# A change to a kernel

A Trainium2 kernel in raw Bass. Each change is traced through the code before it is run; then its result is given, and at the end why.

## The inputs

From the reference program:

~~~python
kernel_name = 'mk_perceiver_d1_seqx_r2_9a9650'
~~~

The reference program's inputs, by name, type and shape:

~~~text
x: float32 [16, 64, 512]
ctx_768: float32 [16, 1601, 384]
L0_xattn_ln1_g: float32 [512]
L0_xattn_ln1_b: float32 [512]
L0_xattn_ln2_g: float32 [384]
L0_xattn_ln2_b: float32 [384]
L0_xattn_Wq: float32 [512, 512]
L0_xattn_bq: float32 [512]
L0_xattn_Wk: float32 [384, 512]
L0_xattn_bk: float32 [512]
L0_xattn_Wv: float32 [384, 512]
L0_xattn_bv: float32 [512]
L0_xattn_Wo: float32 [512, 512]
L0_xattn_bo: float32 [512]
L0_attn_Wq: float32 [512, 512]
L0_attn_bq: float32 [512]
L0_attn_Wk: float32 [512, 512]
L0_attn_bk: float32 [512]
L0_attn_Wv: float32 [512, 512]
L0_attn_bv: float32 [512]
L0_attn_Wo: float32 [512, 512]
L0_attn_bo: float32 [512]
L0_attn_rel_emb: float32 [1023, 32]
L0_ffn_W1: float32 [2048, 512]
L0_ffn_b1: float32 [2048]
L0_ffn_W2: float32 [512, 2048]
L0_ffn_b2: float32 [512]
~~~

## The kernel

This version passes the check below. Parts that the changes do not touch are left out, as marked.

~~~python
from contextlib import ExitStack
import concourse.bass as bass
from concourse import mybir
F32 = mybir.dt.float32
F16 = mybir.dt.float16
BF16 = mybir.dt.bfloat16
ALU = mybir.AluOpType
ACT = mybir.ActivationFunctionType
AX = mybir.AxisListType
P = 128
def build_program(nc, A, out):
    B, L, D = A["x"].shape
    _, S, DC = A["ctx_768"].shape
    E = A["L0_xattn_Wq_turned"].shape[0]
    ROWS = B * L
    NT = ROWS // P
    KD, KC, KE = D // P, DC // P, E // P
    FT = S // P
    TAIL = S - FT * P
    NJ = FT + 1
    NP = B // 2
    CH = 4
# ... lines 23 to 28 stand in the diff
    WARM = 40
    LF = 2
    SMALL_AT = 6
# ... lines 32 to 34 left out
    with ctx:
        def sb(name, shape, dt=F32):
            return ctx.enter_context(nc.sbuf_tensor(name, shape, dt))
        def sem(name):
            return ctx.enter_context(nc.semaphore(name))
        bank = [ctx.enter_context(nc.psum_tensor(f"bank{i}", [P, 512], F32)) for i in range(2)]
        s_ps = ctx.enter_context(nc.psum_tensor("s_ps", [P, 2048], F32))
        scores_ps = [s_ps[:, 0:1024], s_ps[:, 1024:2048]]
        u_ps = ctx.enter_context(nc.psum_tensor("u_ps", [P, 512], F32))
        max_ps = ctx.enter_context(nc.psum_tensor("max_ps", [P, 512], F32))
        ones_f = sb("ones_f", [P, P])
        ident_f = sb("ident_f", [P, P])
# ... lines 47 to 50 left out
        for key, n in (("xattn_ln1_g", KD), ("xattn_ln1_b", KD), ("xattn_bq", KE), ("xattn_bk", KE),
                       ("xattn_ln2_g", KC), ("xattn_ln2_b", KC), ("xattn_bv", KE), ("attn_bq", KD),
                       ("attn_bk", KD), ("ffn_b1", A["L0_ffn_W1_turned"].shape[1] // P)):
# ... lines 54 to 70 left out
        area = sb("area", [P, AREA // 4])
        def carve(at, shape, dt=F32):
            size = 1
            for n in shape[1:]:
                size *= n
            size *= mybir.dt.size(dt)
            assert at % 4 == 0 and at + size <= AREA, (at, size)
            v = area[0:shape[0], at // 4:(at + size + 3) // 4]
            v = v if dt == F32 else v.bitcast(dt)
            if len(shape) > 2:
                letters = "abcde"[:len(shape) - 1]
                v = v.rearrange(f"p ({' '.join(letters)}) -> p {' '.join(letters)}", **{l: n for l, n in zip(letters[1:], shape[2:])})
            return v, at + (size + 3) // 4 * 4
        at = 0
        xwo, at = carve(at, [P, KE, D])
        wvT, at = carve(at, [P, KE, DC])
        wqT, at = carve(at, [P, KE, D])
        wkT, at = carve(at, [P, KE, DC + 1])
        wqk, at = carve(at, [P, KD, DC + 1])
# ... lines 90 to 92 left out
        products, _ = carve(free, [P, D])
        xwvo, at = carve(at, [P, KC, D])
# ... lines 95 to 98 left out
        abv, _ = carve(at, [P, D])
        xvo_bias, at = carve(at, [P, D])
        F = A["L0_ffn_W1_turned"].shape[1]
        KF = F // P
        H = D // A["L0_attn_rel_emb_turned"].shape[0]
        DH = D // H
        HC = P // DH
        HP = H // 2
        REL = 2 * L
        MAXP = (A["L0_attn_rel_emb_turned"].shape[1] + 1) // 2
        rows16, at = carve(at, [P, 5, H])
        relT, at = carve(at, [P, REL])
        xbo, at = carve(at, [P, D])
        abo, at = carve(at, [P, D])
        fb2, at = carve(at, [P, D])
        small, at = carve(at, [P, 80])
        DENSE_BIG = at
        WPIECE = 4 * F // 4
        wsum_raw, _ = carve(0, [P, 4, WPIECE])
        def pair(shape, dt=F32):
            nonlocal at
            v0, at = carve(at, shape, dt)
            v1, at = carve(at, shape, dt)
            return [v0, v1]
        a_sb, at = carve(at, [P, KC, ROWS])
        raw = pair([P, 2, NJ, DC])
        y, free = carve(at - 2 * NJ * DC * 4, [P, NT, D])
        padded, free = carve(free, [P, KE, 32])
        part_rows, free = carve(free, [P, 512])
        assert free <= at
        xT = pair([P, 2, KC, CH * P])
        yw, _ = carve(at - 2 * KC * CH * P * 4, [P, D])
        pb, at = carve(at, [P, NK])
        NS = 2 * NJ
        st = pair([P, NS, 6])
        mv = pair([P, NS, 2])
        ve = pair([P, NS])
        rs = pair([P, NS])
        negmu = pair([P, NS])
        mx, at = carve(at, [P, NCH])
        mone, at = carve(at, [P, 1])
        mq, at = carve(at, [P, 1])
        ebias, at = carve(at, [P, 1])
# ... lines 142 to 147 stand in the diff
        awq, at = carve(at, [P, KD, D])
        awk, at = carve(at, [P, KD, D])
        awv, at = carve(at, [P, KD, D])
        awo, at = carve(at, [P, KD, D])
        cnat, at = carve(at, [P, DC])
        assert at <= DENSE_KEPT
        at = DENSE_BIG
        w1T, at = carve(at, [P, KD, F], F16)
        w2T, at = carve(at, [P, KF, D], F16)
        wraw = pair([P, WPIECE])
        ln2_mv, at = carve(at, [P, NT, 2])
        ln2_r, at = carve(at, [P, NT])
        yn, at = carve(at, [P, D])
        yT, at = carve(at, [P, KD, P])
        q2T, at = carve(at, [P, KD, P])
        k2T, at = carve(at, [P, KD, P])
        v2, at = carve(at, [P, 2, D // 2])
        gs, at = carve(at, [P, H, REL])
        rsk, at = carve(at, [P, H, L])
        ssb, at = carve(at, [P, H, L])
        psb, at = carve(at, [P, H, L])
        ptT, at = carve(at, [P, HP, P])
        ctxT, at = carve(at, [P, KD, P])
        zn, at = carve(at, [P, D])
        zh, at = carve(at, [P, KD, P], F16)
        zl, at = carve(at, [P, KD, P], F16)
        xb2, at = carve(at, [P, D])
        xc, at = carve(at, [P, D])
        wraw += [carve(at + i * WPIECE * 4, [P, WPIECE])[0] for i in range(2)]
        gf, at = carve(at, [P, KF, P])
        gh, at = carve(at, [P, KF, P], F16)
        gl, at = carve(at, [P, KF, P], F16)
        ot, _ = carve(at, [P, D])
        wneg, at = carve(at, [P, WPIECE], F16)
# ... lines 182 to 186 left out
        skew = nc.dram_tensor("skew", (P, H * REL), F32, kind="Internal").ap()
        ws, wr, ww = bank[0], bank[1], max_ps
        hbank = [s_ps[:, 512 * i:512 * (i + 1)] for i in range(HC)]
        gbank = [scores_ps[1][:, 0:512], scores_ps[1][:, 512:1024]]
        names = []
# ... lines 192 to 204 stand in the diff
                    "y_ready y_turned yT_taken").split()
        names += ("q_ps q_taken k_ps k_taken v_ps v_taken relative_ps relative_taken skew_stored skew_loaded").split()
        names += ("att_scores_ps clip_done radd_done rowmax_done rowsub_done rowexp_done rowsum_done row_scale_step "
                    "probs_ready probs_turned probs_taken values_ps values_taken att_out_ps att_out_taken ln2_stats "
                    "ln2_moments ln2_var ln2_rstd z_ready residual2_ready").split()
        names += ("z_turned z_high_ready z_low_ready hidden_ps gelu_done gelu_high_ready gelu_low_ready0 "
# ... lines 211 to 216 stand in the diff
        ctx_in = A["ctx_768"]
        tb = [s_ps[:, 512 * i:512 * (i + 1)] for i in range(4)]
        xb3 = [bank[0], bank[1], max_ps]
# ... lines 220 to 226 stand in the diff
        FBANK = [wr, ww, wr, ww]
        W_BUF = [0, 1, 2, 3, 0, 1, 0, 1]
        W_AFTER = {4: 0, 5: 1, 6: 4, 7: 5}
        NW = 8
# ... lines 231 to 234 left out
        def at_least(eng, semaphore, value):
            if not (isinstance(value, int) and value <= 0):
                eng.wait_ge(semaphore, value)
        def stat_at(u, j):
            return 4 * (j // 2) + 2 * u + j % 2 if j < FT else 2 * FT + u
        POOL_NORMS = 3 * (NB - 1) + 2
        def tiles_of(b):
# ... lines 242 to 248 stand in the diff
        out_rows = out.rearrange("b l d -> (b l) d")
        def rows(t):
            return slice(t * P, (t + 1) * P) if isinstance(t, int) else bass.ds(t * P, P)
# ... lines 252 to 258 left out
        def _(sp):
            sp.dma_start(wkT[:, :, 0:DC], A["L0_xattn_Wk_turned"].rearrange("(c p) d -> p c d", p=P)).then_inc(s["wkT_loaded"], 16)
            sp.dma_start(wqT[:, :, :], A["L0_xattn_Wq_turned"].rearrange("(c p) d -> p c d", p=P)).then_inc(s["wqT_loaded"], 16)
            sp.dma_start(vec[:, :], A["columns"]).then_inc(s["vec_loaded"], 16)
            sp.dma_start(ln2_b, A["L0_xattn_ln2_b"].partition_broadcast(P)).then_inc(s["rows_b_loaded"], 16)
            sp.dma_start(ln1_b, A["L0_xattn_ln1_b"].partition_broadcast(P)).then_inc(s["rows_b_loaded"], 16)
            for t in range(NT):
                sp.dma_start(x_sb[:, t, :], A["x"].rearrange("b l d -> (b l) d")[t * P:(t + 1) * P, :]).then_inc(x_loaded[t // (NT // 2)], 16)
            def load_pair(p, k):
                b = p % 2
                for u in range(2):
                    if 2 * k < FT:
                        full = ctx_in[2 * p + u, 0:FT * P, :].rearrange("(p j) d -> p j d", j=FT)
                        sp.dma_start(raw[b][:, u, 2 * k:2 * k + 2, :], full[:, 2 * k:2 * k + 2, :]).then_inc(raw_loaded[b][k], 16)
                    else:
                        sp.dma_start(raw[b][0:TAIL, u, FT, :], ctx_in[2 * p + u, FT * P:S, :]).then_inc(raw_loaded[b][k], 16)
# ... lines 275 to 288 stand in the diff
                src = w_piece(i)
                sp.dma_start(wsum_raw[:, i % 4, :].rearrange("p (c e) -> p c e", c=src.shape[1]), src).then_inc(wsum_loaded[i % 4], 16)
            sp.wait_ge(s["a_ready"], 2 * KC)
            sp.wait_ge(s["xvo_ps"], XVO_ROW + 1)
            for i in range(4):
                load_for_sum(i)
# ... lines 295 to 307 stand in the diff
            def load_w(i):
                if i in W_AFTER:
                    sp.wait_ge(s["ternary_done"], W_AFTER[i] + 1)
                src = w_piece(i)
                sp.dma_start(wraw[W_BUF[i]].rearrange("p (c e) -> p c e", c=src.shape[1]), src).then_inc(wraw_loaded[W_BUF[i]], 16)
            sp.wait_ge(s["tile_weighted"], NJ * (NP - 1))
            load_w(0)
            load_w(1)
            sp.wait_ge(s["chunk_scored"], NCH * NP)
# ... lines 317 to 322 stand in the diff
                             half.partition_broadcast(L)).then_inc(s["abv_loaded"], 16)
            load_w(4)
            load_w(5)
            def skew_store(t):
                at_least(sp, s["radd_done"], t)
                sp.wait_ge(s["relative_taken"], HC * (t + 1))
                sp.dma_start(skew, gs.rearrange("p h r -> p (h r)")).then_inc(s["skew_stored"], 16)
            def skew_load(t):
                sp.wait_ge(s["skew_stored"], 16 * (t + 1))
                for v in range(2):
                    src = bass.AP(tensor=skew.tensor, offset=v * L * H * REL + L - 1, ap=[[H * REL - 1, L], [REL, H], [1, L]])
                    sp.dma_start(rsk[v * L:(v + 1) * L, :, :], src).then_inc(s["skew_loaded"], 16)
            def store(t):
                wait_alone(sp, s["out_ready"], t + 1)
                sp.dma_start(out_rows[rows(t), :], ot).then_inc(s["stored"], 16)
# ... lines 338 to 347 left out
            sp.wait_ge(s["stored"], 16 * NT)
        @block.gpsimd
        def _(pool):
            pool.memset(ones_f[:, :], 1.0).then_inc(s["consts_ready"], 1)
# ... lines 352 to 356 left out
            for i in range(2):
                sl = slice(NT // 2 * i, NT // 2 * (i + 1))
                pool.wait_ge(s["ln_var"], i + 1)
                pool.tensor_tensor(ln_r[:, sl], ln_ve[:, sl], minus_half[:, 0:NT // 2], ALU.pow).then_inc(s["ln_rstd"], 1)
            def rstd(p, g):
                b, n = p % 2, 4 if g < NB - 1 else 2
                sl = slice(4 * g, 4 * g + n)
                pool.wait_ge(s["var_ready"], NB * p + g + 1)
                pool.tensor_tensor(rs[b][:, sl], ve[b][:, sl], minus_half[:, 0:n], ALU.pow).then_inc(s["rstd_ready"], 1)
                pool.wait_ge(s["negmu_ready"], NB * p + g + 1)
                pool.wait_ge(s["rstd_ready"], NB * p + g + 1)
            def norm(p, j, u):
                b, i, m = p % 2, stat_at(u, j), P if j < FT else TAIL
                pool.tensor_scalar(raw[b][0:m, u, j, :], raw[b][0:m, u, j, :], negmu[b][0:m, i:i + 1], rs[b][0:m, i:i + 1],
# ... lines 371 to 377 stand in the diff
                    pool.wait_ge(s["x_biased"], 1)
                    for t in (2 * (p - 3), 2 * (p - 3) + 1):
                        pool.tensor_tensor(x_sb[:, t, :], x_sb[:, t, :], xbo, ALU.add).then_inc(s["x_biased"], 1)
            for p in range(NP):
# ... lines 382 to 393 left out
            def dense(t, proj, att, ffn):
                if proj:
                    pw(VE1, RS1, t, "ln1_var", "ln1_rstd")
                if att:
                    pool.wait_ge(s["ln2_var"], t)
# ... lines 399 to 404 stand in the diff
        @block.scalar
        def _(act):
            act.wait_ge(s["vec_loaded"], 16)
            for c in range(KD):
                act.wait_ge(s["query_weights_ps"], c + 1)
                act.activation(wqk[:, c, :], tb[c][:, 0:DC + 1], ACT.Identity, bias=0.0, scale=col("xattn_ln1_g", c)).then_inc(s["query_weights_out"], 1)
            def rows_out(h):
                for t in range(NT // 2 * h, NT // 2 * (h + 1)):
                    act.wait_ge(s["xT_ready"], t + 1)
                    act.copy(yT_all[:, :, t * P:(t + 1) * P], xb3[t % 3][:, :].rearrange("p (c r) -> p c r", c=KD)).then_inc(s["yT_out"], 1)
            def xvo_out(i, src):
                act.wait_ge(s["xvo_ps"], i + 1)
                if i < XVO_ROW:
                    if i == 0:
                        act.wait_ge(s["sv_ready"], 1)
                    act.activation(xwvo[:, i, :], src[:, :], ACT.Identity, bias=0.0, scale=col("xattn_ln2_g", i)).then_inc(s["xvo_taken"], 1)
                else:
                    act.copy(xvo_bias, src[:, :]).then_inc(s["xvo_taken"], 1)
            act.wait_ge(s["part_rows_ps"], 1)
            act.copy(part_rows[:, 0:DC + 1], u_ps[:, 0:DC + 1]).then_inc(s["part_rows_out"], 1)
            rows_out(0)
            act.wait_ge(s["query_weights_ps"], KD + 2)
            act.copy(u_const[:, :], u_ps[:, 8:8 + KC]).then_inc(s["query_weights_out"], 1)
            act.copy(c_const[:, :], u_ps[:, 16:17]).then_inc(s["query_weights_out"], 1)
            rows_out(1)
            def magnitude(i, half):
                if half == 0:
                    act.wait_ge(wsum_loaded[i % 4], 16 * (i // 4 + 1))
# ... lines 433 to 447 stand in the diff
                           (s_ps[:, CH * P:FT * P], slice(CH * P, FT * P)))[part]
                act.activation(pb[:, sl], src, ACT.Exp, bias=ebias[:, :], scale=1.0,
                               accum_out=zs[:, part:part + 1]).then_inc(s["exp_done"], 1)
            def pt_out(q, g):
                n = min(CH, NJ - CH * g)
# ... lines 453 to 457 left out
                act.copy(pT[0:m, o:o + n, :], max_ps[0:m, 0:n * P].rearrange("p (s k) -> p s k", k=P)).then_inc(s["pt_taken"], 1)
            def context_out(r):
                act.wait_ge(s["pt_turned"], PT_COUNT[r, NCH] + 1)
                act.copy(cT[:, :, r * P:(r + 1) * P], max_ps[:, 0:KC * P].rearrange("p (c q) -> p c q", c=KC)).then_inc(s["pt_taken"], 1)
            for p in range(NP + 2):
                q, r = p - 1, p - 2
# ... lines 464 to 470 stand in the diff
                            if j == 1:
                                exps(q, 0)
# ... lines 473 to 478 stand in the diff
                        context_out(r)
                    if 2 <= p < 6 and 2 <= b < 6:
# ... lines 481 to 492 left out
            def pt_out(t):
                for i in range(2):
                    act.wait_ge(s["probs_turned"], 2 * t + i + 1)
                    at_least(act, s["values_ps"], t)
                    act.copy(ptT[:, 4 * i:4 * i + 4, :].rearrange("p a b -> p (a b)"), gbank[i]).then_inc(s["probs_taken"], 1)
            def yT_out(t):
                act.wait_ge(s["y_turned"], t + 1)
                at_least(act, s["v_ps"], t)
                act.copy(yT.rearrange("p a b -> p (a b)"), ws[:, :]).then_inc(s["yT_taken"], 1)
# ... lines 502 to 539 left out
        def _(pe):
# ... lines 541 to 557 left out
            def query_constants():
# ... lines 559 to 562 left out
                pe.matmul(u_ps[:, 16:17], part_rows[:, DC:DC + 1].to_broadcast([P, P]), ones_f[:, 0:1], start=True,
                          stop=True).then_inc(s["query_weights_ps"], 1)
            def const_row():
                pe.wait_ge(s["query_weights_out"], KD)
                for c in range(KD):
                    ins = pe.matmul(tb[3][:, c * P:(c + 1) * P], wqk[:, c, DC:DC + 1].to_broadcast([P, P]), ident_f[:, :], start=True, stop=True)
                ins.then_inc(s["crow_ps"], 1)
            def fold(h, m, dst):
                if m == 0:
                    pe.wait_ge(s["yT_out"], NT // 2 * (h + 1))
                    pe.wait_ge(s["query_weights_out"], OUT_C)
                for c in range(KD):
                    ins = pe.matmul(dst[:, :], wqk[:, c, m * P:(m + 1) * P], yT_all[:, c, h * 512:(h + 1) * 512], start=(c == 0), stop=(c == KD - 1))
                ins.then_inc(s["folded_ps"], 1)
            def xvo(i, dst):
# ... lines 578 to 581 left out
                else:
                    for e in range(KE):
                        ins = pe.matmul(dst[:, :], sv_vec[:, e:e + 1].to_broadcast([P, P]), xwo[:, e, :], start=(e == 0), stop=(e == KE - 1))
                ins.then_inc(s["xvo_ps"], 1)
            def extra(j):
                kind, i = EXTRA[j]
                dst = (u_ps, max_ps)[j % 2]
                if kind == "fold":
# ... lines 590 to 598 stand in the diff
            pe.wait_ge(s["query_bias_ready"], 1)
            for e in range(KE):
                ins = pe.matmul(u_ps[32 * e:32 * (e + 1), 0:DC + 1], padded[:, e, :], wkT[:, e, :], start=True, stop=True)
# ... lines 602 to 608 left out
            fold(0, 2, tb[2])
            def turn(p, j):
                b, m, g = p % 2, P if j < FT else TAIL, j // 2
# ... lines 612 to 640 stand in the diff
                                        x[:, u, c, 0:n], start=(c == 0), stop=(c == KC - 1))
                ins.then_inc(s["chunk_scored"], 1)
            def turn_probs(q, g):
                n = min(CH, NJ - CH * g)
                m = P if n == CH else TAIL
                at_least(pe, s["pt_taken"], PT_COUNT[q, g])
                if (q, g) == (SMALL_AT - 1, 2):
                    pe.wait_ge(s["small_step"], 4)
                if q == 0 and g == 0:
                    pe.wait_ge(s["xvo_taken"], WO_OUT + XVO_ROW)
# ... lines 651 to 654 left out
            def weighted(q, j):
# ... lines 656 to 658 left out
                if j % CH == 0:
                    pe.wait_ge(s["pt_taken"], PT_COUNT[q, j // CH] + 1)
# ... lines 661 to 664 left out
            def small_sums(q):
                pe.wait_ge(s["pt_taken"], PT_COUNT[q, 1] + 1)
                pe.wait_ge(s["wsum_done"], 2 * NW)
                pe.matmul(max_ps[:, REL:REL + 2 * NW], ones_f[:, :], sm(WSUM, 2 * NW), start=True, stop=True).then_inc(s["small_ps"], 1)
                pe.wait_ge(s["b1_step"], 1)
                pe.transpose(max_ps[0:1, 2 * P:3 * P], sm(BMAX), ident_f[:, :]).then_inc(s["small_ps"], 1)
            def spread_b1():
                pe.wait_ge(s["b1_step"], 2)
                pe.matmul(max_ps[:, 3 * P:3 * P + 2], ones_f[0:1, :], small[0:1, 44:46], start=True, stop=True).then_inc(s["small_ps"], 1)
            def turn_context(r):
                pe.wait_ge(s["pt_taken"], PT_COUNT[r, NCH])
                pe.wait_ge(s["context_scaled"], r + 1)
                for c in range(KC):
                    ins = pe.transpose(max_ps[:, c * P:(c + 1) * P], cnat[:, c * P:(c + 1) * P], ident_f[:, :])
                ins.then_inc(s["pt_turned"], 1)
            for p in range(NP + 2):
                q, r = p - 1, p - 2
# ... lines 682 to 690 stand in the diff
                        turn_probs(q, (3, 5, 6).index(b) + 1)
                    if p == SMALL_AT and b == 4:
                        small_sums(q)
# ... lines 694 to 708 left out
            pe.wait_ge(s["dense_loaded"], 16 * 4)
# ... lines 710 to 773 left out
            def q_or_k(t, dst, w, done, ffn):
                pe.wait_ge(s["yT_taken"], t + 1)
                if ffn:
                    pe.wait_ge(s["gelu_done"], KF * (t - LF) + (12 if w is awq else 16))
# ... lines 778 to 783 left out
                for c in range(KD):
                    ins = pe.matmul(ws[:, :], ctxT[:, c, :], awo[:, c, :], start=(c == 0), stop=(c == KD - 1))
                ins.then_inc(s["att_out_ps"], 1)
# ... lines 787 to 793 stand in the diff
                    for h in range(HC):
                        ins = pe.matmul(hbank[h][:, c * REL:(c + 1) * REL], q2T[h * DH:(h + 1) * DH, c, :], relT[h * DH:(h + 1) * DH, :],
                                        start=True, stop=True)
# ... lines 797 to 853 left out
        def _(dve):
# ... lines 855 to 895 left out
            def row_stats(h):
# ... lines 897 to 904 left out
                dve.tensor_scalar(ln_ve[:, half[0]:half[-1] + 1], ln_mv[:, half[0]:half[-1] + 1, 1], 1.0 + EPS, EPS * EPS, ALU.mult,
                                  ALU.add).then_inc(s["ln_var"], 1)
            def row_norm(h):
                dve.wait_ge(s["ln_rstd"], h + 1)
                for t in range(NT // 2 * h, NT // 2 * (h + 1)):
                    dve.tensor_scalar(y[:, t, :], x_sb[:, t, :], ln_mv[:, t, 0:1], ln_r[:, t:t + 1], ALU.subtract,
                                      ALU.mult).then_inc(s["ln_done"], 1)
# ... lines 912 to 917 left out
            def weights(h, c, src):
                dve.wait_ge(s["folded_ps"], KC * h + c + 1)
                dve.tensor_scalar(a_sb[:, c, h * 512:(h + 1) * 512], src[:, :], u_const[:, c:c + 1], cols("xattn_ln2_g", c), ALU.add,
                                  ALU.mult).then_inc(s["a_ready"], 1)
            def query_constants():
                dve.wait_ge(s["crow_ps"], 1)
                dve.wait_ge(s["ln_done"], NT)
                for t in range(NT):
                    at_least(dve, s["cq_sums"], t)
                    dve.tensor_tensor_reduce(yw, y[:, t, :], tb[3][:, :], 1.0, 0.0, ALU.mult, ALU.add, cq[:, t:t + 1]).then_inc(s["cq_sums"], 1)
# ... lines 928 to 933 stand in the diff
            dve.wait_ge(s["xvo_loaded"], 32)
            row_sum(2, wvT, ln2_b)
            dve.tensor_tensor(sv_vec[:, :], row_sums[:, 2, :], vector("xattn_bv"), ALU.add).then_inc(s["sv_ready"], 1)
            def own_norm(p, g):
                b, i = p % 2, stat_at(1, 2 * g + 1)
                dve.wait_ge(s["negmu_ready"], NB * p + g + 1)
                dve.wait_ge(s["rstd_ready"], NB * p + g + 1)
                dve.tensor_scalar(raw[b][:, 1, 2 * g + 1, :], raw[b][:, 1, 2 * g + 1, :], negmu[b][:, i:i + 1], rs[b][:, i:i + 1], ALU.add,
# ... lines 942 to 948 stand in the diff
                dve.wait_ge(s["cq_ready"], 1)
                dve.wait_ge(s["pair_max"], p + 1)
                dve.tensor_scalar(mq[:, :], mone[:, :], cq[:, p:p + 1], None, ALU.add).then_inc(s["max_shifted"], 1)
                dve.wait_ge(s["max_shifted"], p + 1)
                dve.tensor_scalar(ebias[:, :], mq[:, :], cq[:, p:p + 1], -1.0, ALU.subtract, ALU.mult).then_inc(s["exp_bias_ready"], 1)
            def reciprocal(q):
                dve.wait_ge(s["exp_done"], 3 * (q + 1))
                dve.tensor_reduce(zt[:, :], zs[:, :], AX.X, ALU.add).then_inc(s["sums_added"], 1)
                dve.wait_ge(s["sums_added"], q + 1)
                dve.reciprocal(rz[:, q % 2:q % 2 + 1], zt[:, :]).then_inc(s["reciprocal_ready"], 1)
            def context(r):
                dve.wait_ge(s["tile_weighted"], NJ * (r + 1))
                dve.wait_ge(s["reciprocal_ready"], r + 1)
                at_least(dve, s["pt_turned"], PT_COUNT[r - 1, NCH] + 1 if r >= 1 else 0)
                dve.tensor_scalar(cnat, u_ps[:, 0:DC], rz[:, r % 2:r % 2 + 1], None, ALU.mult).then_inc(s["context_scaled"], 1)
# ... lines 964 to 968 left out
            def small_values():
                dve.wait_ge(s["small_ps"], 2)
                for w in range(2):
                    link(dve.tensor_reduce(sm(WSCALE + w), max_ps[:, REL + NW * w:REL + NW * (w + 1)], AX.X, ALU.add))
                dve.tensor_reduce(small[0:1, 44:45], max_ps[0:1, 2 * P:3 * P], AX.X, ALU.max).then_inc(s["b1_max_step"], 1)
                dve.tensor_reduce(small[0:1, 45:46], max_ps[0:1, 2 * P:3 * P], AX.X, ALU.max).then_inc(s["b1_max_step"], 1)
# ... lines 975 to 987 left out
            dve.tensor_reduce(sm(BMAX), vec[:, VEC["ffn_b1"][0]:VEC["ffn_b1"][0] + KF], AX.X, ALU.max, apply_absolute_value=True).then_inc(s["b1_step"], 1)
            def ternary(i):
# ... lines 990 to 994 left out
                dst = w1T[:, i, :] if i < NW // 2 else w2T[:, 4 * i - 16:4 * i - 12, :].rearrange("p c e -> p (c e)")
# ... lines 996 to 998 left out
            for p in range(NP + 2):
                q, r = p - 1, p - 2
                for b in range(NB):
# ... lines 1002 to 1005 left out
                    if p < NP and b in (3, 5):
                        chunk_max(p, (b - 3) // 2)
                    if p == SMALL_AT and b == 5:
                        scale_of_hidden()
                    first = NJ * p + LEAD + sum(STATS_AT[:b])
                    for w in range(first, min(first + STATS_AT[b], NJ * NP)):
                        stats(w)
# ... lines 1013 to 1018 stand in the diff
                        context(r)
                    if 0 <= q < NP and b == 2:
                        reciprocal(q)
                    if p == NP and b >= NB - 2:
                        ternary(b - NB + 2)
                    pn, g = (p, b + 1) if b < NB - 1 else (p + 1, 0)
# ... lines 1025 to 1027 left out
            def layer_norm(t, src, dst, stat, mvc, vec_, rsc, names):
                a, b, c_, d_, e_ = names
                dve.bn_stats(sm(stat, 6), src).then_inc(s[a], 1)
# ... lines 1031 to 1033 left out
                dve.tensor_scalar(sm(vec_), sm(mvc + 1), EPS, None, ALU.add).then_inc(s[c_], 1)
                dve.wait_ge(s[d_], t + 1)
                dve.tensor_scalar(dst, src, sm(mvc), sm(rsc), ALU.subtract, ALU.mult).then_inc(s[e_], 1)
            def softmax_a(t):
                dve.wait_ge(s["att_scores_ps"], t + 1)
                at_least(dve, s["rowexp_done"], t)
                dve.tensor_scalar(ssb.rearrange("p (h c) b -> p h (c b)", h=HC), s_ps[:, :].rearrange("p (h n) -> p h n", h=HC)[:, :, 0:KD * L], 1e5, -1e5, ALU.min, ALU.max).then_inc(s["clip_done"], 1)
                dve.wait_ge(s["clip_done"], t + 1)
                dve.wait_ge(s["skew_loaded"], 32 * (t + 1))
                dve.tensor_tensor(ssb, ssb, rsk, ALU.add).then_inc(s["radd_done"], 1)
# ... lines 1044 to 1107 left out
            def dense(t, proj, att, ffn):
# ... lines 1109 to 1126 left out
                if t == 0:
                    dve.wait_ge(s["abv_loaded"], 32)
# ... lines 1129 to 1140 left out
def kernel(**inputs):
# ... lines 1142 to 1147 left out
    given = {name: _np.asarray(a) for name, a in inputs.items()}
    laid = {name: given[name] for name in ("x", "ctx_768", "L0_xattn_ln1_b", "L0_xattn_ln2_b", "L0_xattn_Wo", "L0_xattn_bo",
                                           "L0_attn_Wq", "L0_attn_Wk", "L0_attn_Wv", "L0_attn_Wo", "L0_attn_bv", "L0_attn_bo", "L0_ffn_b2")}
# ... lines 1151 to 1156 stand in the diff
    nc = _bacc.Bacc("TRN2", target_bir_lowering=False, num_devices=1)
    arrays, args = {}, {}
    for name, a in laid.items():
        a = _np.ascontiguousarray(a)
        arrays[f"in_{name}_dram"] = a
        args[name] = nc.dram_tensor(f"in_{name}_dram", a.shape, _mybir.dt.from_np(a.dtype), kind="ExternalInput").ap()
# ... lines 1163 to 1165 left out
~~~

## The check

Each version is built for the chip and then run in the instruction-level simulator with its race detector on. The run must end, and the outputs must be finite and agree with the reference within bounds. A version can fail by a data race, a semaphore race, a deadlock, NaN or inf, wrong values, a read of memory that it has not written, or a refusal by the build. The simulator fills memory that was never written with NaN and refuses most reads of bytes that still belong to an earlier tile.

## Change 1, to the kernel above

~~~diff
--- before.py
+++ after.py
@@ -23,6 +23,8 @@
     NCH = (NJ + CH - 1) // CH
     NL = (NJ + 1) // 2
     LEAD = 6
+    GIVEN = (1, 2)
+    TURNED = [j for j in range(NJ) if j // CH not in GIVEN]
     STATS_AT = [0, 2, 2, 2, 2, 2, 3]
     NB = (NJ + 1) // 2
     NK = FT * P + TAIL
@@ -142,6 +144,8 @@
         zs, at = carve(at, [P, 3])
         zt, at = carve(at, [P, 1])
         rz, at = carve(at, [P, 2])
+        xT_tail, at = carve(at, [P, 2, KC, TAIL])
+        factors = fb2
         pT = yT_all[:, KC, :].rearrange("p (s k) -> p s k", k=P)
         NSLOT = ROWS // P
         at = 0
@@ -192,13 +196,13 @@
         names += ("consts_ready ident_ready padding_set vec_loaded vec_ready rows_b_loaded wqT_loaded wkT_loaded "
                     "xvo_loaded").split()
         names += ("ln_stat ln_aggr ln_var ln_rstd ln_done xT_ready yT_out").split()
-        names += ("query_weights_ps query_weights_out crow_ps cq_products cq_sums cq_ready folded_ps a_ready xvo_ps "
+        names += ("query_weights_ps query_weights_out mean_ps a_centred crow_ps cq_products cq_sums cq_ready folded_ps a_ready xvo_ps "
                     "xvo_taken padding_zeroed row_summed key_bias_ready query_bias_ready sv_ready part_rows_ps part_rows_out").split()
         names += ("key_stats_done key_moments_done negmu_ready var_ready rstd_ready key_normed key_normed_v key_turned "
-                    "turned_copied").split()
+                    "turned_copied factors_ps factors_copied").split()
         names += ("chunk_scored chunk_max pair_max max_shifted exp_bias_ready exp_done sums_added reciprocal_ready "
                     "pt_turned pt_taken tile_weighted context_scaled").split()
-        names += ("dense_loaded rows_loaded abv_loaded zeros_done small_ps b1_step b1_max_step "
+        names += ("dense_loaded fb2_loaded rows_loaded abv_loaded zeros_done small_ps b1_step b1_max_step "
                     "small_step wsum_done wthr_ready neg_done ternary_done "
                     "x_biased").split()
         names += ("xattn_ps xattn_taken residual_ready ln1_stats ln1_moments ln1_var ln1_rstd "
@@ -211,6 +215,7 @@
                     "gelu_low_ready1 ffn_out_ps out_ready stored").split()
         s = {n: sem(n) for n in names}
         raw_loaded = [[sem(f"raw_loaded{b}{k}") for k in range(NL)] for b in range(2)]
+        given_loaded = [sem(f"given_loaded{c}") for c in GIVEN]
         x_loaded = [sem(f"x_loaded{h}") for h in range(2)]
         wsum_loaded = [sem(f"wsum_loaded{i}") for i in range(4)]
         wraw_loaded = [sem(f"wraw_loaded{i}") for i in range(4)]
@@ -220,7 +225,8 @@
         OUT_C = KD + 2
         XVO_ROW, WO_OUT = KC, 1
         EXTRA = {j: ("fold", j) for j in range(KC)}
-        EXTRA |= {KC + i: ("xvo", i) for i in range(XVO_ROW + 1)}
+        EXTRA |= {KC + h: ("mean", h) for h in range(2)}
+        EXTRA |= {KC + 2 + i: ("xvo", i) for i in range(XVO_ROW + 1)}
         PT_USES = [(k, q, g) for k in range(NP + 2) for q, g in ((k - 1, 0), (k - 2, NCH), (k - 1, 1), (k - 1, 2), (k - 1, 3))
                    if 0 <= q < NP]
         PT_COUNT = {(q, g): i for i, (k, q, g) in enumerate(PT_USES)}
@@ -242,7 +248,10 @@
             return range(2 * b, min(2 * b + 2, NJ))
         def score_of(ch):
             return s_ps[:, ch * CH * P:(ch + 1) * CH * P] if ch < NCH - 1 else max_ps[:, 0:TAIL]
-        tbank = [bank[0], bank[1], s_ps[:, 1536:2048]]
+        tbank = [bank[0], bank[1]]
+        factors_bank = s_ps[:, 1536:2048]
+        def slot(ch):
+            return xT_tail if ch == NCH - 1 else xT[ch % 2]
         def wait_alone(eng, semaphore, value):
             eng.wait_ge(s["ident_ready"], 1)
             eng.wait_ge(semaphore, value)
@@ -275,14 +284,25 @@
             def load_next(p, k):
                 sp.wait_ge(s["tile_weighted"], NJ * (p - 2) + min(2 * k + 2, NJ))
                 load_pair(p, k)
+            def load_given(p, ch):
+                at_least(sp, s["chunk_scored"], NCH * (p - 1) + 2 if ch == 1 else NCH * p + 1)
+                i = GIVEN.index(ch)
+                for u in range(2):
+                    sp.dma_start(xT[ch % 2][:, u, :, :], A["ctx_turned"][2 * p + u].rearrange("(c d) k -> d c k", d=P)[:, :, i * CH * P:(i + 1) * CH * P]
+                                 ).then_inc(given_loaded[i], 16)
             for k in range(NL):
                 load_pair(0, k)
+            load_given(0, 1)
             sp.dma_start(wvT, A["L0_xattn_Wv_turned"].rearrange("(c p) d -> p c d", p=P)).then_inc(s["xvo_loaded"], 16)
             sp.dma_start(xwo, A["L0_xattn_Wo"].rearrange("(c p) e -> p c e", p=P)).then_inc(s["xvo_loaded"], 16)
             sp.wait_ge(s["xT_ready"], NT)
             sp.wait_ge(s["cq_sums"], NT)
-            for k in range(NL):
+            for k in range(3):
                 load_pair(1, k)
+            load_given(0, 2)
+            for k in range(3, NL):
+                load_pair(1, k)
+            load_given(1, 1)
             def load_for_sum(i):
                 if i >= 4:
                     sp.wait_ge(s["wsum_done"], 2 * (i - 3))
@@ -295,13 +315,17 @@
             first_rel = MAXP - L
             for h in range(HC):
                 sp.dma_start(relT[h * DH:(h + 1) * DH, :], A["L0_attn_rel_emb_turned"][:, first_rel:first_rel + REL]).then_inc(s["rows_loaded"], 16)
-            for dst, key in ((xbo, "xattn_bo"), (abo, "attn_bo"), (fb2, "ffn_b2")):
+            for dst, key in ((xbo, "xattn_bo"), (abo, "attn_bo")):
                 sp.dma_start(dst, A["L0_" + key].partition_broadcast(P)).then_inc(s["rows_loaded"], 16)
+            load_given(1, 2)
             for p in range(2, NP):
                 for k in range(NL):
                     load_next(p, k)
+                    if k == 2:
+                        load_given(p, 1)
                     if p in (4, 5) and k in (2, 5):
                         load_for_sum(2 * p - 4 + (k - 2) // 3)
+                load_given(p, 2)
             sp.wait_ge(s["wsum_done"], 2 * NW)
             for dst, key in ((awq, "attn_Wq"), (awk, "attn_Wk"), (awv, "attn_Wv"), (awo, "attn_Wo")):
                 sp.dma_start(dst, A["L0_" + key].rearrange("(c p) e -> p c e", p=P)).then_inc(s["dense_loaded"], 16)
@@ -317,6 +341,8 @@
             load_w(2)
             load_w(3)
             sp.wait_ge(s["x_biased"], 1)
+            sp.wait_ge(s["chunk_max"], NCH * NP)
+            sp.dma_start(fb2, A["L0_ffn_b2"].partition_broadcast(P)).then_inc(s["fb2_loaded"], 16)
             for o in range(2):
                 half = A["L0_attn_bv"].rearrange("(c o n) -> o c n", o=2, n=P)[o]
                 sp.dma_start(abv[o * L:(o + 1) * L, 0:D // 2].rearrange("p (c n) -> p c n", n=P),
@@ -371,7 +397,7 @@
                                    ALU.add, ALU.mult).then_inc(s["key_normed"], 1)
             def with_bias(p):
                 if p == 2:
-                    pool.wait_ge(s["rows_loaded"], 16 * (HC + 3))
+                    pool.wait_ge(s["rows_loaded"], 16 * (HC + 2))
                     pool.wait_ge(s["xvo_taken"], WO_OUT + XVO_ROW)
                     pool.tensor_tensor(xbo, xbo, xvo_bias, ALU.add).then_inc(s["x_biased"], 1)
                 else:
@@ -399,6 +425,8 @@
                     pool.tensor_tensor(ln2_r[:, t - 1:t], sm(VE2), minus_half[:, 0:1], ALU.pow).then_inc(s["ln2_rstd"], 1)
                 if ffn:
                     pool.wait_ge(s["att_out_taken"], t - LF + 1)
+                    if t == LF:
+                        pool.wait_ge(s["fb2_loaded"], 16)
                     at_least(pool, s["out_ready"], t - LF)
                     pool.tensor_tensor(xb2, tile(t - LF), fb2, ALU.add).then_inc(s["residual2_ready"], 1)
             run_dense(pool, dense)
@@ -433,15 +461,20 @@
                 part = wsum_raw[:, i % 4, half * WPIECE // 2:(half + 1) * WPIECE // 2]
                 act.activation(part, part, ACT.Abs, bias=0.0, scale=1.0, accum_out=sm(WSUM + 2 * i + half)).then_inc(s["wsum_done"], 1)
             def evacuate(p, j):
-                c, m = NCH * p + j // CH, P if j < FT else TAIL
-                if c == 1:
+                m = P if j < FT else TAIL
+                if p == 0 and j == TURNED[1]:
                     act.wait_ge(s["cq_sums"], NT)
-                at_least(act, s["chunk_scored"], c - 1)
+                at_least(act, s["chunk_scored"], NCH * (p - 1) + 3 if j < FT else NCH * p)
                 for u in range(2):
-                    i = 2 * (NJ * p + j) + u
+                    i = 2 * (len(TURNED) * p + TURNED.index(j)) + u
                     act.wait_ge(s["key_turned"], i + 1)
-                    act.copy(xT[c % 2][:, u, :, (j % CH) * P:(j % CH) * P + m],
-                             tbank[i % 3][:, 0:KC * P].rearrange("p (c k) -> p c k", c=KC)[:, :, 0:m]).then_inc(s["turned_copied"], 1)
+                    act.copy(slot(j // CH)[:, u, :, (j % CH) * P:(j % CH) * P + m],
+                             tbank[i % 2][:, 0:KC * P].rearrange("p (c k) -> p c k", c=KC)[:, :, 0:m]).then_inc(s["turned_copied"], 1)
+            def factors_out(p, ch):
+                i = len(GIVEN) * p + GIVEN.index(ch)
+                act.wait_ge(s["factors_ps"], i + 1)
+                at_least(act, s["chunk_max"], NCH * p + 2 if ch == GIVEN[1] else NCH * (p - 1) + 3)
+                act.copy(factors, factors_bank).then_inc(s["factors_copied"], 1)
             def exps(q, part):
                 act.wait_ge(s["exp_bias_ready"], q + 1)
                 src, sl = ((s_ps[:, 0:CH * P], slice(0, CH * P)), (max_ps[:, 0:TAIL], slice(FT * P, NK)),
@@ -464,7 +497,8 @@
                 for b in range(NB):
                     for j in tiles_of(b):
                         if p < NP:
-                            evacuate(p, j)
+                            if j in TURNED:
+                                evacuate(p, j)
                             if p == 0 and j in EXTRA and EXTRA[j][0] == "xvo":
                                 xvo_out(EXTRA[j][1], (u_ps, max_ps)[j % 2])
                         if 0 <= q < NP and j in (1, 2):
@@ -473,6 +507,8 @@
                                 exps(q, 1)
                             else:
                                 exps(q, 2)
+                    if p < NP and b in (3, 5):
+                        factors_out(p, GIVEN[(b - 3) // 2])
                     if 0 <= q < NP and b in (1, 3, 5, 6):
                         pt_out(q, (1, 3, 5, 6).index(b))
                     if 0 <= r and b == 2:
@@ -590,9 +626,14 @@
                     if i >= 2:
                         pe.wait_ge(s["a_ready"], KC + i - 1)
                     fold(1, i, dst)
+                elif kind == "mean":
+                    pe.wait_ge(s["a_ready"], KC + i + 2)
+                    for c in range(KC):
+                        ins = pe.matmul(dst[:, :], ones_f[:, :], a_sb[:, c, i * 512:(i + 1) * 512], start=(c == 0), stop=(c == KC - 1))
+                    ins.then_inc(s["mean_ps"], 1)
                 else:
                     if i < 2:
-                        pe.wait_ge(s["a_ready"], KC + i + 2)
+                        pe.wait_ge(s["a_centred"], KC * (i + 1))
                     else:
                         pe.wait_ge(s["xvo_taken"], WO_OUT + i - 2)
                     xvo(i, dst)
@@ -612,29 +653,42 @@
                 if p == 0 and j == 0:
                     pe.wait_ge(s["yT_out"], NT)
                 for u in range(2):
-                    i = 2 * (NJ * p + j) + u
-                    if i == 2:
-                        pe.wait_ge(s["cq_sums"], NT)
+                    i = 2 * (len(TURNED) * p + TURNED.index(j)) + u
                     if j % 2 and u:
                         pe.wait_ge(s["key_normed_v"], (NB - 1) * p + g + 1)
                     else:
                         pe.wait_ge(s["key_normed"], POOL_NORMS * p + 3 * g + 2 * (j % 2) + u + 1)
-                    at_least(pe, s["turned_copied"], i - 2)
+                    at_least(pe, s["turned_copied"], i - 1)
                     for c in range(KC):
-                        ins = pe.transpose(tbank[i % 3][:, c * P:c * P + m], raw[b][0:m, u, j, c * P:(c + 1) * P], ident_f[0:m, 0:m])
+                        ins = pe.transpose(tbank[i % 2][:, c * P:c * P + m], raw[b][0:m, u, j, c * P:(c + 1) * P], ident_f[0:m, 0:m])
                     ins.then_inc(s["key_turned"], 1)
+            def spread_factors(p, ch):
+                i = len(GIVEN) * p + GIVEN.index(ch)
+                if i == 0:
+                    pe.wait_ge(s["cq_sums"], NT)
+                pe.wait_ge(s["rstd_ready"], NB * p + 2 * ch + 2)
+                at_least(pe, s["factors_copied"], i)
+                for j in range(CH):
+                    for u in range(2):
+                        at = stat_at(u, CH * ch + j)
+                        ins = pe.matmul(factors_bank[u * L:(u + 1) * L, j * P:(j + 1) * P], rs[p % 2][:, at:at + 1].to_broadcast([P, L]),
+                                        ident_f[:, :], start=True, stop=True)
+                ins.then_inc(s["factors_ps"], 1)
             def scores(p, ch):
-                x = xT[(NCH * p + ch) % 2]
+                x = slot(ch)
                 n = CH * P if ch < NCH - 1 else TAIL
                 if ch == 0 and p in (0, NP // 2):
-                    pe.wait_ge(s["a_ready"], KC * (1 + p // (NP // 2)))
+                    pe.wait_ge(s["a_centred"], KC * (1 + p // (NP // 2)))
                 if ch < NCH - 1:
                     at_least(pe, s["exp_done"], 3 * p - 2 if ch == 0 else 3 * p)
                 elif p:
                     pe.wait_ge(s["pt_taken"], PT_COUNT[p - 1, 3] + 1)
                 else:
                     pe.wait_ge(s["xvo_taken"], WO_OUT + XVO_ROW)
-                pe.wait_ge(s["turned_copied"], 2 * (NJ * p + min(CH * (ch + 1), NJ)))
+                if ch in GIVEN:
+                    pe.wait_ge(given_loaded[GIVEN.index(ch)], 32 * (p + 1))
+                else:
+                    pe.wait_ge(s["turned_copied"], 2 * len(TURNED) * p + (2 * CH if ch == 0 else 2 * len(TURNED)))
                 for c in range(KC):
                     for u in range(2):
                         ins = pe.matmul(score_of(ch)[u * L:(u + 1) * L, 0:n], a_sb[:, c, (2 * p + u) * L:(2 * p + u + 1) * L],
@@ -682,9 +736,12 @@
                 for b in range(NB):
                     if p < NP:
                         for j in tiles_of(b):
-                            turn(p, j)
+                            if j in TURNED:
+                                turn(p, j)
                             if p == 0 and j in EXTRA:
                                 extra(j)
+                        if b in (3, 5):
+                            spread_factors(p, GIVEN[(b - 3) // 2])
                     if 0 <= r and b == 2:
                         turn_context(r)
                     if 0 <= q < NP and b in (3, 5, 6):
@@ -787,7 +844,7 @@
             def relative(t):
                 pe.wait_ge(s["q_taken"], KD * (t + 1))
                 if t == 0:
-                    pe.wait_ge(s["rows_loaded"], 16 * (HC + 3))
+                    pe.wait_ge(s["rows_loaded"], 16 * (HC + 2))
                 at_least(pe, s["clip_done"], t)
                 at_least(pe, s["probs_taken"], 2 * (t - 1))
                 for c in range(KD):
@@ -928,6 +985,11 @@
                 dve.wait_ge(s["cq_sums"], NT)
                 dve.wait_ge(s["query_weights_out"], OUT_C)
                 dve.tensor_scalar(cq[:, :], cq[:, :], c_const[:, :], SCALE, ALU.add, ALU.mult).then_inc(s["cq_ready"], 1)
+            def centre(h, src):
+                dve.wait_ge(s["mean_ps"], h + 1)
+                for c in range(KC):
+                    dve.scalar_tensor_tensor(out=a_sb[:, c, h * 512:(h + 1) * 512], in0=src[:, :], scalar=-1.0 / DC, in1=a_sb[:, c, h * 512:(h + 1) * 512],
+                                             op0=ALU.mult, op1=ALU.add).then_inc(s["a_centred"], 1)
             query_constants()
             for c in range(KC):
                 weights(0, c, tb[c])
@@ -942,7 +1004,11 @@
                                   ALU.mult).then_inc(s["key_normed_v"], 1)
             def chunk_max(p, ch):
                 dve.wait_ge(s["chunk_scored"], NCH * p + ch + 1)
-                dve.tensor_reduce(mx[:, ch:ch + 1], score_of(ch), AX.X, ALU.max).then_inc(s["chunk_max"], 1)
+                if ch in GIVEN:
+                    dve.wait_ge(s["factors_copied"], len(GIVEN) * p + GIVEN.index(ch) + 1)
+                    dve.tensor_tensor_reduce(score_of(ch), score_of(ch), factors, 1.0, -3.0e38, ALU.mult, ALU.max, mx[:, ch:ch + 1]).then_inc(s["chunk_max"], 1)
+                else:
+                    dve.tensor_reduce(mx[:, ch:ch + 1], score_of(ch), AX.X, ALU.max).then_inc(s["chunk_max"], 1)
             def exp_bias(p):
                 dve.wait_ge(s["chunk_max"], NCH * (p + 1))
                 dve.tensor_reduce(mone[:, :], mx[:, :], AX.X, ALU.max).then_inc(s["pair_max"], 1)
@@ -1013,6 +1079,8 @@
                     for j in tiles_of(b):
                         if p == 0 and j in EXTRA and EXTRA[j][0] == "fold":
                             weights(1, EXTRA[j][1], (u_ps, max_ps)[j % 2])
+                        if p == 0 and j in EXTRA and EXTRA[j][0] == "mean":
+                            centre(EXTRA[j][1], (u_ps, max_ps)[j % 2])
                     if p == SMALL_AT and b == 4:
                         small_values()
                     if 0 <= r and b == 1:
@@ -1151,6 +1219,9 @@
     for name in ("L0_xattn_Wq", "L0_xattn_Wk", "L0_xattn_Wv", "L0_ffn_W1", "L0_ffn_W2"):
         laid[name + "_turned"] = turned(given[name])
     laid["L0_attn_rel_emb_turned"] = turned(given["L0_attn_rel_emb"][::-1])
+    keys = given["ctx_768"].shape[1] // P
+    laid["ctx_turned"] = given["ctx_768"][:, :keys * P, :].reshape(-1, P, keys, given["ctx_768"].shape[2])[:, :, 4:12, :].transpose(0, 3, 2, 1).reshape(
+        given["ctx_768"].shape[0], given["ctx_768"].shape[2], 8 * P)
     laid["columns"] = turned(_np.concatenate([given["L0_" + name].reshape(-1, P) for name in
                                               ("xattn_ln1_g", "xattn_ln1_b", "xattn_bq", "xattn_bk", "xattn_ln2_g", "xattn_ln2_b",
                                                "xattn_bv", "attn_bq", "attn_bk", "ffn_b1")]))
~~~

### Trace

1. The hunks in order.
 - Constants: `GIVEN = (1, 2)` and `TURNED`.
 - Carves: `xT_tail` is new, and `factors` is an alias of `fb2`.
 - Names: adds `mean_ps`, `a_centred`, `factors_ps`, `factors_copied`, `fb2_loaded` and two `given_loaded`.
 - `EXTRA`: two "mean" entries, xvo moved by two tiles.
 - `tbank` drops to two banks; `factors_bank` is `s_ps[:, 1536:2048]`; `slot`.
 - SP: `load_given` writes `xT[ch % 2]`; pair 1 loads are split; the `fb2` load moves late.
 - Pool: `rows_loaded` count, wait on `fb2_loaded`.
 - ACT: `evacuate` recounted, `factors_out` added.
 - PE: mean matmuls, `turn` recounted, `spread_factors`, `scores` waits.
 - DVE: `centre`, and `chunk_max` with a product.
 - Host: `ctx_turned`.

2. Sizes. `STATS_AT` has 7 entries, summing to 13, so NB=7 and NJ=13 fit, giving FT=12 and NCH=4. `tb[3]` with `c * P` for c in KD gives KD=4, D=512. Two halves of 512 rows give ROWS=1024, NT=8. `u*L` halves of P give L=64, B=16, NP=8. For KC, the earlier seven extras and `u_ps[:, 0:DC + 1]` fit KC=3. TURNED = [0,1,2,3,12], five tiles.

3. EXTRA on PE. Folds are at j=0,1,2 (u, max, u), means at j=3 (max) and j=4 (u), xvo at j=5..8 (max, u, max, u). Does mean 0 overwrite fold 1 in `max_ps`? It waits `a_ready` 5, which is `weights(1,1)`. Mean 1 waits 6, covering both `u_ps` and its a_sb inputs. xvo 0 waits `a_centred` 3 and xvo 1 waits 6; xvo 2 and 3 wait `xvo_taken` 1 and 2. Each bank is drained before reuse. Closed by those waits.

4. Centring. `ones_f` against `a_sb` sums over all DC on every partition. `centre` multiplies the PSUM sum by -1/DC and adds a_sb, so there is one PSUM input and one SBUF input. It waits `mean_ps`, which follows the PE wait on `a_ready`, so the earlier DVE writes are complete. `scores` then waits `a_centred` 3 for p=0 and 6 for p=4. With a centred, raw keys lose their mean in the product, so scaling by rstd is enough.

5. Column order. `raw` takes key p*12+j. `ctx_turned` reshapes to (P, 12), takes j 4:12 and transposes to (d, j, p); slice i*512 therefore gives chunk 1 as j 4..7 and chunk 2 as j 8..11. `spread_factors` writes rstd of `stat_at(u, 4*ch+j)` to columns j*P. The orders agree.

6. Factor path. Chunk 1 waits `rstd_ready` 7p+4, chunk 2 waits 7p+6; groups 2,3 and 4,5 are covered. `factors_bank` formerly held the crow for `query_constants`; PE waits `cq_sums` NT first. `factors_out` for chunk 1 of pair p waits `chunk_max` 4(p-1)+3, and chunk 2 waits 4p+2, so `factors` is not overwritten while read. `chunk_max` waits `factors_copied` 2p+1 or 2p+2. The late `fb2` load waits `chunk_max` 32, and Pool waits `fb2_loaded` 16. Closed.

7. Turning. Two banks with i = 10p + 2*index + u: `turned_copied` i-1 means the copy of i-2 is done. Chunk 0 into `xT[0]` waits `chunk_scored` 4(p-1)+3, which is chunk 2 of the previous pair. The tail waits 4p, the previous tail. Score waits are 10p+8 and 10p+10. Correct.

8. Could SP deadlock? `load_given(0, 2)` waits `chunk_scored` 1 after k=0..2 of pair 1. DVE during p=0 issues stats up to w=18, tile 5 of pair 1, k=2, already loaded. The next stats, w=19 in p=1, need k=3, issued before `load_given(1, 1)`. In the middle, `load_given(3, 1)` follows `load_next(3, 2)` with `tile_weighted` 19, and waits `chunk_scored` 10. `load_given(7, 2)` waits 29. Only earlier work is needed as far as the printed lines show; the lines placing `scores` and `weighted` are left out.

9. Who else owns the bytes of `xT`? The kernel has `yw, _ = carve(at - 2 * KC * CH * P * 4, [P, D])` immediately after `xT = pair([P, 2, KC, CH * P])`. One xT buffer is 2*3*512*4 = 12288 bytes per partition, exactly what is subtracted, so `yw` is the first 2048 bytes of `xT[1]`, i.e. `xT[1][:, 0, 0, 0:512]`. No hunk moves it.

10. `yw` is written by DVE: `dve.tensor_tensor_reduce(yw, y[:, t, :], tb[3][:, :], ...)` for t=0..7, after `crow_ps` 1 and `ln_done` 8. Before the change, the first writer of `xT[1]` was ACT in `evacuate` for c==1, guarded by `act.wait_ge(s["cq_sums"], NT)`. After it, ACT writes only `xT[0]` and `xT_tail`; the retained wait at `TURNED[1]` guards tile 1 into `xT[0]`.

11. The new first writer of `xT[1]` is `load_given(0, 1)`. Its guard value is NCH*(0-1)+2 = -2, and `at_least` emits no wait for values at or below 0. On SP it comes after `load_pair(0, k)` and before `sp.wait_ge(s["xT_ready"], NT)` and `sp.wait_ge(s["cq_sums"], NT)`. The SP lines printed ahead of it are loads without waits. Does the reverse order hold, with DVE waiting for the load? `given_loaded[0]` is waited on in `scores`, long after. `query_constants` waits `crow_ps`, `ln_done` and its own `cq_sums`, and those printed waits do not mention `given_loaded`.

12. So the u=0 DMA write of `xT[1]` and eight DVE writes of `yw` touch the same bytes unordered. The 16 DMA engines obey completion semaphores only, as the Trainium skill's DMA page states, so no queue position helps. If DVE lands last, c=0 of the first batch row's chunk 1 keys is also replaced by products, a wrong value behind the race.

13. Other given loads: `load_given(0, 2)` waits `chunk_scored` 1 and comes after the `cq_sums` wait; `load_given(1, 1)` waits 2. Both are ordered with previous readers. The growth by `xT_tail` is 24*TAIL bytes and the limit lines are left out, so no total can be formed.

14. Weighing: the counts, banks and layout hold. The unguarded load at step 11 is structural, present on every schedule, with overlapping writes by a DMA and DVE. Wrong values would be the consequence, but the race detector meets the pair first. A data race is forecast.

Verdict before the run: it fails with a data race (chance of passing: 4 in 100).

### Result

The version failed with a data race.

~~~text
RaceCondition: Single-core race (core 0)
WRITE(area) without proper synchronization with prior op WRITE(area) that updates given_loaded1 to 16, but this WRITE only waited on given_loaded1 >= 0. The prior op is SDMA packets on HWDGE queue of SP (qSPDynamicHW) engines 0,1,2,3,4,5,6,7,8,9,10,11,12,13,14,15 (#27 on engine 0).
Prior Instruction I-79 :  SP DMACopy out=[dt.float32@area_set+38696:[[44528, 128], [512, 3], [1, 512]]] in=[dt.float32@in_ctx_turned_dram_set:[[1024, 128], [131072, 3], [1, 512]]] queue=qSPDynamicHW mode=Copy oob_is_err=True cce_op=AluOpType.bypass single_packet=False ant_dge_precooked=True  update:S[given_loaded1]+=16
Current Instruction I-6029 : DVE TENSOR_TENSOR_REDUCE wait:S[ln_done]>=8 out=[dt.float32@area_set+38696:[[44528, 128], [1, 512]], dt.float32@cq_set:[[8, 128], [1, 1]]] in=[dt.float32@area_set+25640:[[44528, 128], [1, 512]], dt.float32@s_ps_set+1536:[[2048, 128], [1, 512]], 0, 1] isa_opcode=174 verify=True op_name=TENSOR_TENSOR_REDUCE rd1_en=True subdim=0 shape=CustomDveShape.TTSS imm2=0.0 row=1 perf_max=0 stateful=False 
~~~

## Trying a fix

Steps 9 to 12 found it: the prior `WRITE(area)` is `load_given(0, 1)` updating `given_loaded1`, the current one is DVE's `yw` product, both at `area_set+38696`. The repair can order that load after `cq_sums` reaches `NT`; SP's existing wait supplies this. The other given loads already follow it.

~~~diff
--- before.py
+++ after.py
@@ -293,9 +293,9 @@
             for k in range(NL):
                 load_pair(0, k)
-            load_given(0, 1)
             sp.dma_start(wvT, A["L0_xattn_Wv_turned"].rearrange("(c p) d -> p c d", p=P)).then_inc(s["xvo_loaded"], 16)
             sp.dma_start(xwo, A["L0_xattn_Wo"].rearrange("(c p) e -> p c e", p=P)).then_inc(s["xvo_loaded"], 16)
             sp.wait_ge(s["xT_ready"], NT)
             sp.wait_ge(s["cq_sums"], NT)
+            load_given(0, 1)
             for k in range(3):
                 load_pair(1, k)
~~~

Each `yw` write increments `cq_sums`, so all eight are complete before SP issues the moved load. DVE's printed path to `cq_sums` does not need `given_loaded`, and `scores(0, 1)` still waits for 32, so no cycle or count changes. No bytes are added. The remaining risk is a second fault that the first race hid, most likely in the factor path or an alias made in left-out lines. Chance of passing: 82 in 100.

The patched version passed the check.

The run confirms that the order suffices in the simulator; the patched version was not run on a chip. The patch cures the fault: all eight `yw` writes complete before SP issues `load_given(0, 1)`. It gives up that load's overlap with the query constants and keeps the rest of the change. Carving `yw` over bytes that no early load writes is another place to mend.

## Why change 1 failed

The rule that decides the case is in the code: two writes to the same bytes by a DMA and by DVE need an order that waits enforce, and a guard whose value is −2 supplies none. Before the change, ACT wrote `xT[1]` first, behind `act.wait_ge(s["cq_sums"], NT)`.

A chip could be harmed: if the load lands before the last product is written, the part of pair 0's chunk 1 keys in `xT[1][:, 0, 0, 0:512]` is overwritten. If it lands last, only scratch is lost.

The trace in hindsight. Steps 9 to 11 decided it and hold. Step 12 is false in "The 16 DMA engines obey completion semaphores only": the Trainium skill's page on DMA bandwidth and descriptors says that these engines do not wait on semaphores; the wait happens on the issuing sequencer before dispatch. The conclusion stands. Step 8 rested partly on left-out lines that place `scores` and `weighted`, and step 13 left the space total open. The patched version moves one load and keeps those carves; its pass settles both for the simulator and the build.

To carry over. When a buffer gets a new, earlier first writer, list every scratch view carved over its bytes. Then, where the new write and the scratch's uses are issued by different engines, as here by SP and DVE, check that waits, direct or through other engines, put the new write after that scratch's last use, or the scratch's first use after the last read of what was written. In this kernel `at_least` emits no wait at all when its value is zero or less, as on a first trip.
